# Ordering of the vector engine's Winograd activation sums in the shared `st` scratch of a raw-semaphore two-layer FFN kernel

A Trainium2 kernel in raw Bass, reviewed for correctness before it was run.

## The reference

~~~python
import numpy as np
import jax
import jax.numpy as jnp
def _softmax(x, axis=-1):
    return jax.nn.softmax(x, axis=axis)
def _gelu(x):
    return jax.nn.gelu(x, approximate=True)
def _silu(x):
    return jax.nn.silu(x)
def _sigmoid(x):
    return jax.nn.sigmoid(x)
def _layernorm(x, axis=-1, eps=1e-05):
    m = jnp.mean(x, axis=axis, keepdims=True)
    v = jnp.var(x, axis=axis, keepdims=True)
    return (x - m) / jnp.sqrt(v + eps)
def _scatter_add(tgt, idx, src, axis=0):
    return tgt.at[idx].add(src)
def _segment_sum(src, seg, n):
    return jax.ops.segment_sum(src, seg, n)
kernel_name = 'mk_adaln_ffn_d2_seqx_r4_a31d63'
def setup_inputs(seed: int=0):
    np.random.seed(seed)
    _w = jnp.asarray
    def _rec_inputs():
        import jax
        import jax.numpy as jnp
        _rk = jax.random.key(seed)
        x = -7.109e-05 + 0.9999 * jax.random.normal(jax.random.fold_in(_rk, 1), (32, 64, 1024), jnp.float32)
        _lenS = 64 - jax.random.randint(jax.random.fold_in(_rk, 7), (32,), 0, max(1, 64 // 4) + 1, jnp.int32)
        _lenS2 = 64 - jax.random.randint(jax.random.fold_in(_rk, 8), (32,), 0, max(1, 64 // 4) + 1, jnp.int32)
        itok_B_0_15 = jax.random.randint(jax.random.fold_in(_rk, 11), (32,), 0, 16, jnp.int32)
        return (x, itok_B_0_15)
    x, itok_B_0_15 = _rec_inputs()
    def _L0_cond_setup():
        import jax, jax.numpy as jnp
        import numpy as np
        NUM_CONDITIONS = 16
        IN_CH = 64
        OUT_CH = 64
        B = 64
        T = 1024
        key = jax.random.key(seed)
        k_x, k_w, k_c = jax.random.split(key, 3)
        x = jax.random.normal(k_x, (B, IN_CH, T), dtype=jnp.float32)
        bound = float(np.sqrt(6.0 / IN_CH))
        weights = jax.random.uniform(k_w, (NUM_CONDITIONS, IN_CH, OUT_CH), dtype=jnp.float32, minval=-bound, maxval=bound)
        condition = jax.random.randint(k_c, (B,), 0, NUM_CONDITIONS, dtype=jnp.int64)
        return {'x': x, 'weights': weights, 'condition': condition}
    _L0_cond_all = _L0_cond_setup()
    _L0_cond_in = {k: v for k, v in _L0_cond_all.items() if k in ('weights',)}
    del _L0_cond_all
    def _L0_ffn_setup():
        import jax, jax.numpy as jnp
        import numpy as np
        M = 1024
        K = 1024
        def _make_2to4_mask(key, shape):
            scores = jax.random.normal(key, shape)
            g = scores.reshape(shape[0], shape[1] // 4, 4)
            rank = jnp.argsort(jnp.argsort(-jnp.abs(g), axis=-1), axis=-1)
            return (rank < 2).reshape(shape).astype(jnp.float32)
        key = jax.random.key(seed)
        k_x, k_w12, k_b12, k_w3, k_b3, k_m = jax.random.split(key, 6)
        x = jax.random.normal(k_x, (4, 512, K), dtype=jnp.float32)
        w12_dense = jax.random.normal(k_w12, (2 * M, K), dtype=jnp.float32) * (1.0 / np.sqrt(K))
        mask12 = _make_2to4_mask(k_m, (2 * M, K))
        w12 = w12_dense * mask12
        b12 = jax.random.normal(k_b12, (2 * M,), dtype=jnp.float32) * 0.01
        w3 = jax.random.normal(k_w3, (M, M), dtype=jnp.float32) * (1.0 / np.sqrt(M))
        b3 = jax.random.normal(k_b3, (M,), dtype=jnp.float32) * 0.01
        return {'x': x, 'w12': w12, 'b12': b12, 'w3': w3, 'b3': b3}
    _L0_ffn_all = _L0_ffn_setup()
    _L0_ffn_in = {k: v for k, v in _L0_ffn_all.items() if k in ('w12', 'b12', 'w3', 'b3')}
    del _L0_ffn_all
    def _L1_cond_setup():
        import jax, jax.numpy as jnp
        import numpy as np
        SCALING = 16.0 / 16
        key = jax.random.key(seed)
        k1, k2, k3, k4, k5 = jax.random.split(key, 5)
        B, S, D_IN, D_OUT, R, N_ADPT = (8, 512, 1024, 1024, 16, 16)
        x = jax.random.normal(k1, (B, S, D_IN), dtype=jnp.float32)
        adapter_indices = jax.random.randint(k2, (B,), 0, N_ADPT, dtype=jnp.int32)
        W = jax.random.normal(k3, (D_IN, D_OUT), dtype=jnp.float32) * 0.02
        lora_A = jax.random.normal(k4, (N_ADPT, D_IN, R), dtype=jnp.float32) * 0.02
        lora_B = jax.random.normal(k5, (N_ADPT, R, D_OUT), dtype=jnp.float32) * 0.02
        return {'x': x, 'adapter_indices': adapter_indices, 'W': W, 'lora_A': lora_A, 'lora_B': lora_B}
    _L1_cond_all = _L1_cond_setup()
    _L1_cond_in = {k: v for k, v in _L1_cond_all.items() if k in ('W', 'lora_A', 'lora_B')}
    del _L1_cond_all
    def _L1_ffn_setup():
        import jax, jax.numpy as jnp
        import numpy as np
        import math
        B, S, IN, OUT = (4, 512, 1024, 1024)
        E, R, K = (8, 64, 128)
        SCALE = 64.0 / 64.0
        MULTIPLIER = 1.0
        key = jax.random.key(seed)
        ks = jax.random.split(key, 6)
        return {'x': jax.random.normal(ks[0], (B, S, IN), jnp.float32), 'W_org': jax.random.normal(ks[1], (OUT, IN), jnp.float32) * 0.02, 'lora_down': jax.random.normal(ks[2], (E, IN, R), jnp.float32) * 0.02, 'lora_up': jax.random.normal(ks[3], (E, R, OUT), jnp.float32) * 0.02, 'lora_keys': jax.random.normal(ks[4], (E, K), jnp.float32), 'Wq': jax.random.normal(ks[5], (K, IN), jnp.float32) * 0.02}
    _L1_ffn_all = _L1_ffn_setup()
    _L1_ffn_in = {k: v for k, v in _L1_ffn_all.items() if k in ('W_org', 'lora_down', 'lora_up', 'lora_keys', 'Wq')}
    del _L1_ffn_all
    return {'x': x, 'itok_B_0_15': itok_B_0_15, 'L0_cond_weights': _L0_cond_in['weights'], 'L0_ffn_w12': _L0_ffn_in['w12'], 'L0_ffn_b12': _L0_ffn_in['b12'], 'L0_ffn_w3': _L0_ffn_in['w3'], 'L0_ffn_b3': _L0_ffn_in['b3'], 'L1_cond_W': _L1_cond_in['W'], 'L1_cond_lora_A': _L1_cond_in['lora_A'], 'L1_cond_lora_B': _L1_cond_in['lora_B'], 'L1_ffn_W_org': _L1_ffn_in['W_org'], 'L1_ffn_lora_down': _L1_ffn_in['lora_down'], 'L1_ffn_lora_up': _L1_ffn_in['lora_up'], 'L1_ffn_lora_keys': _L1_ffn_in['lora_keys'], 'L1_ffn_Wq': _L1_ffn_in['Wq']}
def reference(x, itok_B_0_15, L0_cond_weights, L0_ffn_w12, L0_ffn_b12, L0_ffn_w3, L0_ffn_b3, L1_cond_W, L1_cond_lora_A, L1_cond_lora_B, L1_ffn_W_org, L1_ffn_lora_down, L1_ffn_lora_up, L1_ffn_lora_keys, L1_ffn_Wq):
    import jax
    import jax.numpy as jnp
    def _L0_cond_ref(x, weights, condition):
        import jax, jax.numpy as jnp
        import numpy as np
        NUM_CONDITIONS = 16
        IN_CH = 64
        OUT_CH = 64
        B = 64
        T = 1024
        W = weights[condition]
        return jnp.einsum('bct,bcd->bdt', x, W)
    def _L0_ffn_ref(x, w12, b12, w3, b3):
        import jax, jax.numpy as jnp
        import numpy as np
        M = 1024
        K = 1024
        def _make_2to4_mask(key, shape):
            scores = jax.random.normal(key, shape)
            g = scores.reshape(shape[0], shape[1] // 4, 4)
            rank = jnp.argsort(jnp.argsort(-jnp.abs(g), axis=-1), axis=-1)
            return (rank < 2).reshape(shape).astype(jnp.float32)
        x12 = jnp.einsum('bsk,mk->bsm', x, w12) + b12
        x1, x2 = jnp.split(x12, 2, axis=-1)
        x4 = jax.nn.silu(x1) * x2
        return jnp.einsum('bsm,nm->bsn', x4, w3) + b3
    def _L1_cond_ref(x, adapter_indices, W, lora_A, lora_B):
        import jax, jax.numpy as jnp
        import numpy as np
        SCALING = 16.0 / 16
        base_out = jnp.einsum('bsi,io->bso', x, W)
        A = lora_A[adapter_indices]
        Bm = lora_B[adapter_indices]
        xr = jnp.einsum('bsi,bir->bsr', x, A)
        lora_out = jnp.einsum('bsr,bro->bso', xr, Bm)
        return base_out + lora_out * SCALING
    def _L1_ffn_ref(x, W_org, lora_down, lora_up, lora_keys, Wq):
        import jax, jax.numpy as jnp
        import numpy as np
        import math
        B, S, IN, OUT = (4, 512, 1024, 1024)
        E, R, K = (8, 64, 128)
        SCALE = 64.0 / 64.0
        MULTIPLIER = 1.0
        base = jnp.einsum('bsi,oi->bso', x, W_org)
        q = jnp.einsum('bi,ki->bk', x.mean(axis=1), Wq)
        scores = jnp.einsum('bk,ek->be', q, lora_keys) / math.sqrt(K)
        coeffs = jax.nn.softmax(scores, axis=-1)
        h = jnp.einsum('bsi,eir->bser', x, lora_down)
        delta = jnp.einsum('be,bser,ero->bso', coeffs, h, lora_up)
        return base + delta * (SCALE * MULTIPLIER)
    x = x + _L0_ffn_ref(_L0_cond_ref(x, L0_cond_weights, itok_B_0_15), L0_ffn_w12, L0_ffn_b12, L0_ffn_w3, L0_ffn_b3)
    x = x + _L1_ffn_ref(_L1_cond_ref(x, itok_B_0_15, L1_cond_W, L1_cond_lora_A, L1_cond_lora_B), L1_ffn_W_org, L1_ffn_lora_down, L1_ffn_lora_up, L1_ffn_lora_keys, L1_ffn_Wq)
    return x
_drawn_inputs = setup_inputs
def setup_inputs(seed=0):
    import zlib
    import numpy as np
    out = dict(_drawn_inputs(seed))
    spreads = {}
    factors = {'L0_ffn_b12': 7.104, 'L0_ffn_b3': 7.284, 'L1_ffn_lora_keys': 8.0, 'L1_ffn_Wq': 8.0}
    for name, (base, spread) in spreads.items():
        noise = np.random.default_rng([zlib.crc32(name.encode()), seed]).standard_normal(out[name].shape)
        drawn = base * np.exp(spread * noise) if base else spread * noise
        out[name] = jnp.asarray(drawn.astype(out[name].dtype))
    for name, factor in factors.items():
        out[name] = (out[name] * factor).astype(out[name].dtype)
    return out
~~~

## The kernel before

This version failed with a data race:

~~~text
RaceCondition: Single-core race (core 0)
WRITE(st) without proper synchronization with prior op READ(st) which is DVE instruction #21, but this WRITE is only synchronized with DVE instructions through #18.
Prior Instruction I-8121 : DVE TensorTensor wait:S[s_hi_done]>=4 out=[dt.float32r@s_lo_set+2048:[[4096, 128], [1, 2048]]] in=[dt.float32@st_set:[[4096, 128], [1, 2048]], dt.float32@s_hi_set+2048:[[4096, 128], [1, 2048]]] op=AluOpType.subtract  update:S[s_ready]++1
Current Instruction I-8126 : DVE TensorTensor out=[dt.float32@st_set:[[4096, 128], [1, 2048]]] in=[dt.float32@r_set:[[20480, 128], [1, 2048]], dt.float32@r_set+4096:[[20480, 128], [1, 2048]]] op=AluOpType.subtract  update:S[s_made]++1
~~~

Parts that the change does not touch are left out, as marked.

~~~python
from contextlib import ExitStack
import concourse.bass as bass
from concourse import mybir
from concourse.alu_op_type import AluOpType as ALU
F32 = mybir.dt.float32
F32R = mybir.dt.float32r
I32 = mybir.dt.int32
ACT = mybir.ActivationFunctionType
AX_X = mybir.AxisListType.X
P = 128
B, S, D = 32, 64, 1024
K = D // P
HALVES = 2
TOK = B * S // HALVES
TN = 512
TILES = TOK // TN
BT = TN // S
BH = TOK // S
PAIRS = BH // 2
RANK = 16
E, ER = 8, 64
KE = E * ER // P
NCOND = 16
KEY = 128
SCORE_SCALE = 1.0 / (S * KEY ** 0.5)
PRODUCTS = 7
IN_X = (0, 2, 3, 4)
TO_BLOCK = (0, 0, 2, 3, 1, 3, 2)
W11, W12, W21, W22, WE = range(5)
W_OF = (W11, W21, WE, W11, W22, W12, W21)
KINDS = ("up0", "up1", "down", "lin", "expin", "base", "expup")
STAGES = [(h, kind) for h in range(HALVES) for kind in KINDS]
NSTAGE = len(STAGES)
NPAIR = {"expup": 2}
NGROUP = {"expin": 2}
LAST = NSTAGE * PRODUCTS - 1
def np_of(s):
    return NPAIR.get(STAGES[s][1], 4)
def ng_of(s):
    return NGROUP.get(STAGES[s][1], 4)
def stage_of(h, kind):
    return h * len(KINDS) + KINDS.index(kind)
# ... lines 43 to 47 left out
def act_first(n):
    s, i = divmod(n, PRODUCTS)
    kind = STAGES[s][1]
    if kind in ("up0", "up1"):
        if i in (0, 2, 3):
            return [("snap", n, 0)] if i != 2 else [("snap", n, 0)] + [("silu", n - 1, g) for g in groups_of(s, 1)]
# ... lines 54 to 56 left out
def act_second(n):
    s, i = divmod(n, PRODUCTS)
    kind = STAGES[s][1]
    if kind in ("up0", "up1"):
        if i in (0, 2, 3):
            return [("snap", n, 1)]
# ... lines 63 to 69 left out
def dve_part(n, j):
    s, i = divmod(n, PRODUCTS)
    kind = STAGES[s][1]
    if kind in ("up0", "up1"):
        if i in (1, 5, 6):
            return [("add", n, j)]
# ... lines 76 to 81 left out
def dve_post(n):
    s, i = divmod(n, PRODUCTS)
    kind = STAGES[s][1]
    if kind in ("up0", "up1") and i == 6:
        return [("gate", n, g) for g in range(ng_of(s))]
    if kind == "expin":
        return {4: [("scale", n, 0)], 5: [("scale", n, 1)], 6: [("scale", n, 3), ("scale", n, 2)]}.get(i, [])
    return []
GROUP_AT, SNAP_AT, SUM_AT = {}, {}, {}
# ... lines 91 to 101 left out
S_ORDER = {"S1": 1, "S2": 2, "S4": 3, "S3": 4}
def s_at(s, name):
    return 4 * s + S_ORDER[name]
T_ORDER = ("T1", "T2", "T3", "T4")
# ... lines 106 to 108 left out
def build(nc, x_pairs, x_t, idx, cond_t, b_upgate, b_down, lora_a, lora_b, keys_t, wq_t,
          w_up0, w_up1, w_down, w_lin, w_expin, w_base, w_expup, out_t):
    w_dram = {"up0": w_up0, "up1": w_up1, "down": w_down, "lin": w_lin, "expin": w_expin,
              "base": w_base, "expup": w_expup}
    with ExitStack() as ctx:
        def sb(name, shape, dt=F32):
            return ctx.enter_context(nc.sbuf_tensor(name, shape, dt))
        def sem(name):
            return ctx.enter_context(nc.semaphore(name))
# ... lines 118 to 122 left out
        cond_sb = sb("cond_sb", [P, NCOND, S])
        mix = sb("mix", [P, PAIRS, P])
        xr = sb("xr", [P, TILES, TN])
        wq_sb = sb("wq_sb", [P, K * KEY])
# ... lines 127 to 139 left out
        banks = ctx.enter_context(nc.psum_tensor("banks", [P, 8, TN], F32))
# ... lines 141 to 151 left out
        x_loaded = [sem(f"x_loaded{c}") for c in range(4)]
        mixed_full = sem("mixed_full")
        mixed_copied = sem("mixed_copied")
        w_loaded = [sem(f"w_loaded{b}") for b in range(4)]
        t_made = sem("t_made")
        t_hi_done, t_ready = sem("t_hi_done"), sem("t_ready")
        s_made = sem("s_made")
        s_hi_done, s_ready = sem("s_hi_done"), sem("s_ready")
        group_done = sem("group_done")
        snapped, summed = sem("snapped"), sem("summed")
# ... lines 162 to 175 left out
        def act_blocks(s):
            h, kind = STAGES[s]
            if kind == "expup":
                return [r[:, 8 + b // 2, (b % 2) * 2 * TN:(b % 2 + 1) * 2 * TN] for b in range(4)]
            base = first_block(h, kind in ("up0", "up1", "lin"))
            return [r[:, base + b, :] for b in range(4)]
        def out_blocks(s):
            h, kind = STAGES[s]
            p, q = first_block(h, True), first_block(h, False)
            if kind in ("up0", "up1"):
                sub = int(kind[2])
                return [r[:, q + sub, :], None, r[:, q + 2 + sub, :], r[:, 8, :]]
# ... lines 188 to 216 left out
        def wait_block(eng, s, b):
            h, kind = STAGES[s]
            if kind in ("up0", "up1"):
                eng.wait_ge(mixed_copied, h * PAIRS + (PAIRS // 2 if b < 2 else PAIRS))
            elif kind == "down":
                made = phase_of(h, "up0" if b % 2 == 0 else "up1", 4 if b < 2 else 6)
                eng.wait_ge(summed, SUM_AT["gate", made, 3])
            elif kind == "lin":
# ... lines 225 to 242 left out
        def make_mixing(eng, copy, half, blocks):
            with eng.Fori(0, PAIRS // 2) as i:
                for parity, j in blocks:
                    rows = slice(j * S, (j + 1) * S)
# ... lines 247 to 252 left out
        def sync_engine(sp):
            sp.dma_start(idx_sb[:, :], idx).then_inc(idx_loaded, 16)
            def load_w(s, b):
# ... lines 256 to 259 left out
                if s > 0 and b == W22:
                    sp.wait_ge(t_made, tmade_at(s - 1, "T3", 1))
                sp.dma_start(w[:, b, 0:ng_of(s) * np_of(s) * P], w_dram[STAGES[s][1]][b]).then_inc(w_loaded[b], 16)
            def load_x(h, c):
                if c >= 4:
                    sp.wait_ge(mixed_full, h * PAIRS + c - 3)
                elif h > 0:
                    sp.wait_ge(s_ready, phase_of(h - 1, "expup", 5 if c < 2 else 4) + 1)
                sp.dma_start(st[:, c % 4 // 2, c % 2 * D:(c % 2 + 1) * D], x_pairs[h * PAIRS + c]).then_inc(
                    x_loaded[c % 4], 16)
            def load_xres(h, b):
                up = stage_of(h, "up1")
                if b == 3:
                    sp.wait_ge(s_ready, up * PRODUCTS + 6 + 1)
                else:
                    sp.wait_ge(s_made, s_at(up, "S4" if b == 1 else "S3"))
# ... lines 276 to 297 left out
            load_x(0, 3)
            for c in range(4, PAIRS):
                load_x(0, c)
            for b in (W21, W12, W22):
# ... lines 302 to 304 left out
            for s in range(NSTAGE):
                h, kind = STAGES[s]
                if kind == "up1":
                    gather_a(h, 0)
# ... lines 309 to 329 left out
                if kind == "expup" and h + 1 < HALVES:
                    for c in range(4, PAIRS):
                        load_x(h + 1, c)
        def pool_engine(pool):
# ... lines 334 to 369 left out
            for s in range(NSTAGE):
                h, kind = STAGES[s]
                if kind == "lin":
                    pool.wait_ge(b_gathered, (h + 1) * BH * 16)
# ... lines 374 to 376 left out
                if kind == "down" and h + 1 < HALVES:
                    pool.wait_ge(mixed_full, (h + 1) * PAIRS)
                    make_mixing(pool, pool.tensor_copy, h + 1, [(0, 0), (1, 0), (0, 1), (1, 1)])
        def tensor_engine(pe):
# ... lines 381 to 387 left out
            def wait_bank_free(n, g):
                s, i = divmod(n, PRODUCTS)
                h, kind = STAGES[s]
                if kind == "up0" and i < 2:
                    pe.wait_ge(mixed_copied, h * PAIRS + (5, 7)[i] + g // 2)
                elif kind == "expin" and i == 0 or kind == "base" and i == 0 and g < 2:
                    wait_taken(pe, n - PRODUCTS + 4, g)
# ... lines 395 to 410 left out
                i = n % PRODUCTS
                t, col = (1 if i >= 5 else 0), (g if i in (1, 6) else 4 + g) * P
                return pe.matmul(banks[:, bank_of(n, g), :], lora_b_sb[:, t, col:col + P], xr[:, t, :],
                                 start=start, stop=stop, skip_group_check=True)
            def lora_in(h, t, bank):
                s = stage_of(h, "lin")
                pe.wait_ge(a_laid, h * TILES + t + 1)
                wait_taken(pe, s * PRODUCTS - 1, bank - 4)
                for b in (2 * t, 2 * t + 1):
                    wait_block(pe, s, b)
                for k in range(K):
                    x1 = act_blocks(s)[2 * t + k // 4][:, k % 4 * TN:(k % 4 + 1) * TN]
                    last = pe.matmul(banks[:, bank, :], lora_a_sb[:, t, k, :], x1, start=(k == 0), stop=(k == K - 1))
                last.then_inc(xr_full, 1)
            def mixing(h):
                for c in range(PAIRS):
                    bank = 2 * (c % 4)
                    pe.wait_ge(mix_made[0], h * PAIRS + c + 1)
                    pe.wait_ge(mix_made[1 + c % 2], h * (PAIRS // 2) + c // 2 + 1)
                    pe.wait_ge(x_loaded[c % 4], (h * 2 + c // 4 + 1) * 16)
                    if c >= 4:
                        pe.wait_ge(mixed_copied, h * PAIRS + c - 3)
                    elif h > 0:
                        for g in (bank % 4, bank % 4 + 1):
                            wait_taken(pe, phase_of(h - 1, "expup", 4 if bank < 4 else 6), g)
                    out = banks[:, bank:bank + 2, :].rearrange("p a (k m) -> p (a k) m", m=P)
                    x_c = st[:, c % 4 // 2, c % 2 * D:(c % 2 + 1) * D]
                    for k in range(K):
                        last = pe.matmul(out[:, k, :], x_c[:, k * P:(k + 1) * P], mix[:, c, :], start=True, stop=True)
                    last.then_inc(mixed_full, 1)
            def route(h, i):
                if i == 1:
                    pe.wait_ge(wq_loaded, 16)
                    pe.wait_ge(y_summed, (h + 1) * 4)
                    wait_taken(pe, phase_of(h, "lin", 6), 3)
                    for k in range(K):
                        last = pe.matmul(router[:, 0:BH], wq_sb[:, k * P:(k + 1) * P], y_sum[:, k, :],
                                         start=(k == 0), stop=(k == K - 1))
                    last.then_inc(q_full, 1)
                if i == 2:
                    pe.wait_ge(q_copied, h + 1)
                    pe.wait_ge(small_loaded, 48)
                    pe.matmul(router[0:BH, 32:32 + E], q_sb[:, :], keys_sb[:, :],
                              start=True, stop=True).then_inc(scores_full, 1)
                if i == 4:
                    pe.wait_ge(rows_done, h + 1)
                    pe.wait_ge(consts_made, 5)
                    for k in range(KE):
                        rows = coef_rows[:, 2 * k:2 * k + 2, :].rearrange("b e r -> b (e r)")
                        last = pe.matmul(router[:, 64 + k * BH:64 + (k + 1) * BH], rows, ident[:, :],
                                         start=True, stop=True)
                    last.then_inc(coef_full, 1)
            pe.wait_ge(mix_zeroed, 2)
            for n in range(LAST + 1):
                s, i = divmod(n, PRODUCTS)
                h, kind = STAGES[s]
                if kind == "up0" and i == 0:
                    mixing(h)
                if kind == "lin" and i < 2:
                    lora_in(h, i, (4, 7)[i])
                for g in range(ng_of(s)):
                    pe.wait_ge(s_ready, n + 1)
                    pe.wait_ge(t_ready, t_at(n, 0 if g in groups_of(s, 0) else 1))
                    if s > 0 or i > 1 or kind == "up0":
                        wait_bank_free(n, g)
                    out = banks[:, bank_of(n, g), :]
                    lora = kind == "lin" and i in (1, 4, 5, 6)
                    for p in range(np_of(s)):
                        end = p == np_of(s) - 1 and not lora
                        last = product(out, n, g, p, i in (0, 1, 5) and p == 0, end)
                    if lora:
                        pe.wait_ge(xr_ready, h * TILES + (2 if i >= 5 else 1))
                        pe.wait_ge(b_gathered, (h + 1) * BH * 16)
                        if i == 6:
                            pe.wait_ge(b_diffed, h + 1)
                        last = lora_out(n, g, False, True)
                    last.then_inc(group_done, 1)
                if kind == "expin":
                    route(h, i)
        def scalar_engine(act):
            for j in range(2):
                act.dma_start(cond_sb[j * S:(j + 1) * S, :, :], cond_t).then_inc(cond_loaded, 16)
            act.wait_ge(idx_loaded, 16)
            make_mixing(act, act.copy, 0, [(1, 1)])
            def s_split(n):
                s, i = divmod(n, PRODUCTS)
                if n >= 2:
                    act.wait_ge(group_done, group_end(n - 2))
                if i in (0, 1, 6):
                    wait_block(act, s, {0: 0, 1: 1, 6: 3}[i])
                else:
                    act.wait_ge(s_made, s_at(s, {2: "S2", 3: "S1", 4: "S4", 5: "S3"}[i]))
                act.copy(s_hi[:, n % 2, s_range(n)], s_source(n)).then_inc(s_hi_done, 1)
            def t_split(n):
                s, i = divmod(n, PRODUCTS)
                for j in range(2):
                    if n >= 2:
                        act.wait_ge(group_done, group_end(n - 2))
                    if i in (0, 1, 4):
                        act.wait_ge(w_loaded[W_OF[i]], (s + 1) * 16)
                    else:
                        act.wait_ge(t_made, tmade_at(s, {2: "T2", 3: "T1", 5: "T3", 6: "T4"}[i], j))
                    cols = t_range(n, j)
                    act.copy(t_hi[:, n % 2, cols], w[:, W_OF[i], cols]).then_inc(t_hi_done, 1)
            def take(whats):
                for op, n, at in whats:
                    s, i = divmod(n, PRODUCTS)
                    h, kind = STAGES[s]
                    if op == "snap":
                        act.wait_ge(group_done, GROUP_AT[n, groups_of(s, at)[-1]])
                        if kind == "up0" and h > 0 and i in (0, 2):
                            act.wait_ge(stored[TO_BLOCK[i] // 2 * 2], 32)
                        if kind == "up1" and h > 0 and i in (0, 2):
                            act.wait_ge(stored[TO_BLOCK[i] // 2 * 2 + 1], 32)
                        if kind == "up1" and i == 3:
                            act.wait_ge(summed, SUM_AT["gate", n - PRODUCTS + 3, 3])
                        act.copy(half_block(n, at), half_banks(n, at)).then_inc(snapped, 1)
                    else:
                        sub, j = int(kind[2]), (0 if at in groups_of(s, 0) else 1)
                        act.wait_ge(small_loaded, 48)
                        act.wait_ge(summed, SUM_AT["add", n, j])
                        m = sub * 4 + at
                        act.activation(group_block(n, at), group_block(n, at), ACT.Silu,
                                       bias=b_up_sb[:, m:m + 1]).then_inc(snapped, 1)
            def mixing(h):
                for c in range(PAIRS):
                    t = c // (PAIRS // 2)
                    act.wait_ge(mixed_full, h * PAIRS + c + 1)
                    base = first_block(h, True) + 2 * t
                    dst = r[:, base:base + 2, :].rearrange("p a (k n) -> p (a k) n", n=TN)
                    src = banks[:, 2 * (c % 4):2 * (c % 4) + 2, :].rearrange("p a (k m) -> p (a k) m", m=P)
                    act.copy(dst[:, :, c % 4 * P:(c % 4 + 1) * P], src).then_inc(mixed_copied, 1)
                    if c == PAIRS // 2 - 1:
                        s_split(phase_of(h, "up0", 0))
            def lay_a(h, t):
                act.wait_ge(a_gathered, (h * TILES + t + 1) * BT * 16)
                if h > 0 and t == 0:
                    act.wait_ge(group_done, group_end(phase_of(h - 1, "expup", 6)))
                act.copy(lora_a_sb[:, t, :, :].rearrange("p k (b c) -> p k b c", c=RANK),
                         a_raw.rearrange("p (b k c) -> p k b c", k=K, c=RANK)).then_inc(a_laid, 1)
            def store(h, b, j):
                act.wait_ge(summed, SUM_AT["add", phase_of(h, "expup", (1, 4, 6, 5)[b]), j])
                m, t = b % 2, b // 2
                k = m * 4 + 2 * j
                dst = out_t[k:k + 2, :, h * TOK + t * TN:h * TOK + (t + 1) * TN].rearrange("k p n -> p k n")
                src = r[:, first_block(h, True) + b, j * 2 * TN:(j + 1) * 2 * TN].rearrange("p (k n) -> p k n", n=TN)
                act.dma_start(dst, src).then_inc(stored[b], 16)
            t_split(0)
            mixing(0)
            for n in range(LAST + 1):
                s, i = divmod(n, PRODUCTS)
                h, kind = STAGES[s]
                if n > 0:
                    take(act_second(n - 1))
                if n < LAST:
                    if (n + 1) % (len(KINDS) * PRODUCTS):
                        s_split(n + 1)
                    t_split(n + 1)
                if kind == "expin" and i == 3:
                    act.wait_ge(bias_done, h + 1)
                    act.activation(sexp[:, :], router[0:BH, 32:32 + E], ACT.Exp, bias=sbias[:, :],
                                   scale=SCORE_SCALE, accum_out=ssum[:, :]).then_inc(exp_done, 1)
                take(act_first(n))
                if kind == "up1" and i == 5:
                    lay_a(h, 0)
                if kind == "down" and i == 3:
                    lay_a(h, 1)
                if kind == "expup":
                    for b in {3: (0,), 6: (1, 3)}.get(i, ()):
                        store(h, b, 0)
                        store(h, b, 1)
                    if i == 6:
                        store(h, 2, 0)
                        store(h, 2, 1)
                        if h + 1 < HALVES:
                            mixing(h + 1)
            for b in range(4):
                act.wait_ge(stored[b], HALVES * 2 * 16)
        def vector_engine(dve):
            def lo(out, value, hi):
                return dve.tensor_tensor(out, value, hi.bitcast(F32), ALU.subtract)
            dve.memset(mix[0:S, :, S:P], 0.0).then_inc(mix_zeroed, 1)
            dve.memset(mix[S:P, :, 0:S], 0.0).then_inc(mix_zeroed, 1)
            dve.wait_ge(idx_loaded, 16)
            make_mixing(dve, dve.tensor_copy, 0, [(0, 1)])
            def s_split(n):
                dve.wait_ge(s_hi_done, n + 1)
                lo(s_lo[:, n % 2, s_range(n)], s_source(n), s_hi[:, n % 2, s_range(n)]).then_inc(s_ready, 1)
            def t_split(n):
                for j in range(2):
                    cols = t_range(n, j)
                    dve.wait_ge(t_hi_done, t_at(n, j))
                    lo(t_lo[:, n % 2, cols], w[:, W_OF[n % PRODUCTS], cols],
                       t_hi[:, n % 2, cols]).then_inc(t_ready, 1)
            def s_sum(s, name):
                a, n = act_blocks(s), s * PRODUCTS
                lower, upper = st[:, 0, s_range(n)], st[:, 1, s_range(n)]
                if name == "S1":
                    wait_block(dve, s, 2)
                    wait_block(dve, s, 3)
                    dve.tensor_tensor(lower, a[2], a[3], ALU.add).then_inc(s_made, 1)
                elif name == "S2":
                    wait_block(dve, s, 0)
                    dve.wait_ge(s_made, s_at(s, "S1"))
                    dve.tensor_tensor(upper, lower, a[0], ALU.subtract).then_inc(s_made, 1)
                elif name == "S4":
                    wait_block(dve, s, 1)
                    dve.tensor_tensor(upper, a[1], upper, ALU.subtract).then_inc(s_made, 1)
                else:
                    dve.tensor_tensor(lower, a[0], a[2], ALU.subtract).then_inc(s_made, 1)
            def take(whats):
                for op, n, at in whats:
                    s, i = divmod(n, PRODUCTS)
                    h, kind = STAGES[s]
                    if op == "add":
                        dve.wait_ge(group_done, GROUP_AT[n, groups_of(s, at)[-1]])
                        if kind in ("up0", "up1", "lin", "expin"):
                            dve.wait_ge(snapped, SNAP_AT["snap", n - {1: 1, 5: 2, 6: 4}[i], at])
                        elif kind == "down":
                            dve.wait_ge(xres_loaded[TO_BLOCK[i]], (h + 1) * 16)
                        elif i in (1, 5, 6):
                            dve.wait_ge(summed, SUM_AT["add", n - {1: 1, 5: 2, 6: 4}[i], at])
                        dve.tensor_tensor(half_block(n, at), half_banks(n, at), half_block(n, at),
                                          ALU.add).then_inc(summed, 1)
                    elif op == "addb":
                        j = 0 if at in groups_of(s, 0) else 1
                        dve.wait_ge(group_done, GROUP_AT[n, at])
                        if i == 4:
                            dve.wait_ge(xres_loaded[1], (h + 1) * 16)
                            dve.wait_ge(small_loaded, 48)
                        else:
                            dve.wait_ge(summed, SUM_AT["add", n - {1: 1, 5: 2, 6: 4}[i], j])
                            dve.wait_ge(small_loaded, 48)
                        m = TO_BLOCK[i] % 2 * 4 + at
                        dve.scalar_tensor_tensor(out=group_block(n, at), in0=banks[:, bank_of(n, at), :],
                                                 scalar=b_dn_sb[:, m:m + 1], in1=group_block(n, at),
                                                 op0=ALU.add, op1=ALU.add).then_inc(summed, 1)
                    elif op == "gate":
                        sub = int(kind[2])
                        m = K + sub * 4 + at
                        if i == 4:
                            dve.wait_ge(group_done, GROUP_AT[n, at])
                            dve.wait_ge(snapped, SNAP_AT["silu", n - 3, at])
                            up, gate = banks[:, bank_of(n, at), :], group_block(n, at, 0)
                        else:
                            j = 0 if at in groups_of(s, 0) else 1
                            dve.wait_ge(snapped, SNAP_AT["silu", n, at])
                            dve.wait_ge(summed, SUM_AT["add", n - 1, j])
                            up, gate = group_block(n, at, 3), group_block(n, at, 2)
                        dve.wait_ge(small_loaded, 48)
                        dve.scalar_tensor_tensor(out=gate, in0=up, scalar=b_up_sb[:, m:m + 1], in1=gate,
                                                 op0=ALU.add, op1=ALU.mult).then_inc(summed, 1)
                    else:
                        dve.wait_ge(coef_ready, h + 1)
                        made = n // PRODUCTS * PRODUCTS + (1, 4, 6, 5)[at]
                        if at == 1:
                            dve.wait_ge(snapped, SNAP_AT["snap", made, 1])
                        else:
                            dve.wait_ge(summed, SUM_AT["add", made, 1])
                        t, m = at // 2, at % 2
                        block = out_blocks(s)[at].rearrange("p (k b n) -> p k b n", k=2, n=S)
                        by = coef[:, 2 * m:2 * m + 2, t * BT:(t + 1) * BT].unsqueeze(3).to_broadcast([P, 2, BT, S])
                        dve.tensor_tensor(block, block, by, ALU.mult).then_inc(summed, 1)
            def mask_xr(h, t, bank):
                dve.wait_ge(consts_made, 5)
                dve.wait_ge(xr_full, h * TILES + t + 1)
                dve.tensor_tensor(xr[:, t, :].rearrange("p (b n) -> p b n", n=S),
                                  banks[:, bank, :].rearrange("p (b n) -> p b n", n=S),
                                  mask[:, :].unsqueeze(2).to_broadcast([P, BT, S]), ALU.mult).then_inc(xr_ready, 1)
            def sum_y(s, b):
                wait_block(dve, s, b)
                t, m = b // 2, b % 2
                dve.tensor_reduce(y_sum[:, m * 4:(m + 1) * 4, t * BT:(t + 1) * BT],
                                  act_blocks(s)[b].rearrange("p (k b n) -> p k b n", k=4, n=S),
                                  AX_X, ALU.add).then_inc(y_summed, 1)
            def route(h, i):
                if i == 2:
                    dve.wait_ge(q_full, h + 1)
                    dve.tensor_copy(q_sb[:, :], router[:, 0:BH]).then_inc(q_copied, 1)
                if i == 3:
                    dve.wait_ge(scores_full, h + 1)
                    dve.reduce_max(smax[:, :], router[0:BH, 32:32 + E], AX_X).then_inc(max_done, 1)
                    dve.wait_ge(max_done, h + 1)
                    dve.tensor_scalar(sbias[:, :], smax[:, :], -SCORE_SCALE, None, ALU.mult).then_inc(bias_done, 1)
                if i == 4:
                    dve.wait_ge(exp_done, h + 1)
                    dve.reciprocal(sinv[:, :], ssum[:, :]).then_inc(inv_done, 1)
                    dve.wait_ge(inv_done, h + 1)
                    dve.tensor_scalar(coef_rows[:, :, :], sexp[:, :].unsqueeze(2).to_broadcast([BH, E, ER]),
                                      sinv[:, :], None, ALU.mult).then_inc(rows_done, 1)
                if i == 5:
                    dve.wait_ge(coef_full, h + 1)
                    dve.tensor_copy(coef[:, :, :].rearrange("p k b -> p (k b)"),
                                    router[:, 64:64 + KE * BH]).then_inc(coef_ready, 1)
            t_split(0)
            s_split(0)
            for n in range(LAST + 1):
                s, i = divmod(n, PRODUCTS)
                h, kind = STAGES[s]
                if n > 0:
                    take(dve_part(n - 1, 1))
                if kind == "expin":
                    route(h, i)
                if i in (2, 3):
                    s_sum(s, "S4" if i == 2 else "S3")
                if kind == "lin" and i == 0:
                    mask_xr(h, 0, 4)
                if n < LAST:
                    if (n + 1) % (len(KINDS) * PRODUCTS):
                        s_split(n + 1)
                    t_split(n + 1)
                if kind == "lin" and i == 1:
                    mask_xr(h, 1, 7)
                if n > 0:
                    take(dve_post(n - 1))
                if (kind == "lin" and i in (2, 5, 6)) or (kind == "expin" and i == 0):
                    sum_y(stage_of(h, "expin"), {2: 0, 5: 1, 6: 3, 0: 2}[i])
                if i == 0:
                    s_sum(s, "S1")
                    s_sum(s, "S2")
                take(dve_part(n, 0))
                if kind == "expup" and i == 6 and h + 1 < HALVES:
                    take(dve_part(n, 1))
                    s_split(n + 1)
            take(dve_part(LAST, 1))
        with nc.Block() as block:
            @block.sync
            def _(sp):
                sync_engine(sp)
            @block.gpsimd
            def _(pool):
                pool_engine(pool)
            @block.tensor
            def _(pe):
                tensor_engine(pe)
            @block.scalar
            def _(act):
                scalar_engine(act)
            @block.vector
            def _(dve):
                vector_engine(dve)
def kernel(x, itok_B_0_15, L0_cond_weights, L0_ffn_w12, L0_ffn_b12, L0_ffn_w3, L0_ffn_b3,
           L1_cond_W, L1_cond_lora_A, L1_cond_lora_B, L1_ffn_W_org, L1_ffn_lora_down,
           L1_ffn_lora_up, L1_ffn_lora_keys, L1_ffn_Wq):
    import numpy as np
    import concourse.bacc as bacc
    from concourse.bass_utils import run_bass_kernel_spmd
    def blocks(wt, pairs, groups):
        wt = np.asarray(wt).reshape(2, pairs, P, 2, groups, P)
        return wt.transpose(0, 3, 2, 4, 1, 5).reshape(4, P, groups * pairs * P)
    x, itok = np.asarray(x), np.asarray(itok_B_0_15)
    w12 = np.asarray(L0_ffn_w12).T.reshape(D, 2, 2, D // 2)
    b12 = np.asarray(L0_ffn_b12)
    lora_a = np.asarray(L1_cond_lora_A).reshape(NCOND, K, P, RANK).transpose(0, 2, 1, 3)
    ins = {
        "x_pairs": x.reshape(B // 2, P, D),
        "x_t": x.reshape(B * S, K, P).transpose(1, 2, 0),
        "idx": itok.reshape(1, B),
        "cond_t": np.asarray(L0_cond_weights).transpose(1, 0, 2),
        "b_upgate": b12.reshape(2 * K, P).T,
        "b_down": np.asarray(L0_ffn_b3).reshape(K, P).T,
        "lora_a": lora_a.reshape(NCOND, P, K * RANK),
        "lora_b": np.asarray(L1_cond_lora_B),
        "keys_t": np.asarray(L1_ffn_lora_keys).T,
        "wq_t": np.asarray(L1_ffn_Wq).T.reshape(K, P, KEY).transpose(1, 0, 2).reshape(P, K * KEY),
        "w_up0": blocks(w12[:, :, 0].reshape(D, D), 4, 4),
        "w_up1": blocks(w12[:, :, 1].reshape(D, D), 4, 4),
        "w_down": blocks(np.asarray(L0_ffn_w3).T, 4, 4),
        "w_lin": blocks(L1_cond_W, 4, 4),
        "w_expin": blocks(np.asarray(L1_ffn_lora_down).transpose(1, 0, 2).reshape(D, E * ER), 4, 2),
        "w_base": blocks(np.asarray(L1_ffn_W_org).T, 4, 4),
        "w_expup": blocks(np.asarray(L1_ffn_lora_up).reshape(E * ER, D), 2, 4),
    }
    ins = {name: np.ascontiguousarray(a) for name, a in ins.items()}
    nc = bacc.Bacc("TRN2", target_bir_lowering=False, num_devices=1, dynamic_dma_scratch_size=4096)
    args = {name: nc.dram_tensor(name + "_in", a.shape, mybir.dt.from_np(a.dtype), kind="ExternalInput").ap()
            for name, a in ins.items()}
    out_t = nc.dram_tensor("out_t", (K, P, B * S), F32, kind="ExternalOutput").ap()
    build(nc, out_t=out_t, **args)
    r = run_bass_kernel_spmd(nc, [{name + "_in": a for name, a in ins.items()}], core_ids=[0])
    got = np.asarray(r.results[0]["out_t"])
    return np.ascontiguousarray(got.transpose(2, 0, 1).reshape(B, S, D))
~~~

## The change

The kernel runs seven-product Winograd block matmuls with hi/lo fp32r splits. The vector engine forms the activation sums S1 to S4 in the two halves of `st`. The change makes each sum wait until the split that last read its half has retired, using the engine's own `s_ready` count. S1 of an `up0` stage also waits on `mixed_full`, because the mixing step uses the same scratch for the loaded x.

~~~diff
--- before.py
+++ after.py
@@ -607,17 +607,23 @@
                 lower, upper = st[:, 0, s_range(n)], st[:, 1, s_range(n)]
                 if name == "S1":
                     wait_block(dve, s, 2)
                     wait_block(dve, s, 3)
+                    if s > 0:
+                        dve.wait_ge(s_ready, n - PRODUCTS + 5 + 1)
+                    if STAGES[s][1] == "up0":
+                        dve.wait_ge(mixed_full, (STAGES[s][0] + 1) * PAIRS)
                     dve.tensor_tensor(lower, a[2], a[3], ALU.add).then_inc(s_made, 1)
                 elif name == "S2":
                     wait_block(dve, s, 0)
                     dve.wait_ge(s_made, s_at(s, "S1"))
                     dve.tensor_tensor(upper, lower, a[0], ALU.subtract).then_inc(s_made, 1)
                 elif name == "S4":
                     wait_block(dve, s, 1)
+                    dve.wait_ge(s_ready, n + 2 + 1)
                     dve.tensor_tensor(upper, a[1], upper, ALU.subtract).then_inc(s_made, 1)
                 else:
+                    dve.wait_ge(s_ready, n + 3 + 1)
                     dve.tensor_tensor(lower, a[0], a[2], ALU.subtract).then_inc(s_made, 1)
             def take(whats):
                 for op, n, at in whats:
                     s, i = divmod(n, PRODUCTS)
~~~

## The check

The check is the build for the chip, then a run in the instruction-level simulator with its race detector on. The run must end, and the outputs must be finite and agree with the reference within bounds. The ways it can end:

A. it passes
B. a data race: two accesses to the same memory (SBUF, PSUM or DRAM) that nothing orders, a PSUM bank conflict among them
C. a semaphore race: a wait that different increments can meet, or an increment or clear that is not ordered with a wait and can change what the wait sees
D. deadlock or hang: instructions wait on each other for ever, whether the build finds the cycle, the simulator stops, or the run times out
E. NaN or inf turns up in an output or on the way
F. wrong values: finite, but they differ from the reference by more than the check allows
G. a read of memory that was never written or still holds another tile's data, or an access out of bounds
H. the build refuses the kernel: no space, an operand or instruction that the hardware rules do not allow, or a check of the builder such as low-precision accumulation
I. the chip stops the program with an error

## The review, before the run

**The reported race.** S3 of stage 0 overwrote `lower` with no wait on the completion of `s_split(3)`, which reads it. The new `dve.wait_ge(s_ready, n + 3 + 1)` needs s_ready = 4, which `s_split(3)` raises in iteration 2. S3 is issued in iteration 3, so the race is closed and there is no self-deadlock.

**S4.** It overwrites `upper`, last read by `s_split(2)`. The wait is s_ready ≥ n+3, raised in iteration 1 and used in iteration 2. ACT's read of `upper` is covered because that split waited on `s_hi_done`. Safe.

**S1 and S2 across stages.** `lower` was last read by product 5 of the previous stage and `upper` by product 4. `n - PRODUCTS + 5 + 1` covers both, since `s_ready` rises once per product in order. S2 follows S1 through `s_made`. Safe.

**`st` as mixing scratch.** S1 of `up0` waits for `mixed_full` at 8 and then 16, which is exactly eight PE increments per half. PE itself waited on `x_loaded`. `load_x` of the next half waits for splits 5 and 4 of `expup`. Safe.

**Residual loads.** `load_xres` overwrites activation blocks 0, 1 and 2 after `s_made` of S4 or S3, and block 3 after `s_ready` of product 6. Those sums also carry the earlier splits' reads. Safe.

**Split and router buffers.**
- `s_lo` and `t_lo`: ACT waits `group_end(n - 2)` and DVE then waits on the hi count. Safe.
- Router scratch in the second half: `exp_done`, `coef_full` and `scores_full` close the reuse of `sbias`, `sinv`, `coef_rows` and `q_sb`. Safe.

**The seam between the halves deserves the least trust.** The vector loop begins each iteration with `take(dve_part(n - 1, 1))`. At the end of `expup`, i = 6, h = 0 (n = 48) it also runs `take(dve_part(n, 1))` and then `s_split(n + 1)`.

Iteration 49 then starts with `take(dve_part(48, 1))` once more. The arguments are the same and no guard is visible. `dve_part` looks like a pure function of its arguments. Its `expup` branch is among the lines left out, but the call after the loop, `take(dve_part(LAST, 1))`, expects an add there. `take` removes no duplicates. The add for product 48, half 1, therefore appears to be issued twice.

The second add has three consequences:

- **Write against a store.** It writes `half_block(48, 1)`, the upper half of block 2. `store(0, 2, 1)` on ACT needs only the first add's `summed` count before its DMA reads those bytes. DVE never waits on `stored[2]`. Only ACT does, much later, in the `up0` snap of product 2. Nothing orders the DVE write with the DMA read.
- **PSUM.** It reads the banks of product 48's groups 2 and 3. The mixing code releases banks 4 to 7 on product 6, so these should be banks 6 and 7. PE `mixing(1)` takes them at c = 3 and again at c = 7. For c = 7 PE waits only on `mixed_copied` and its inputs. Nothing orders that write with the second DVE read.
- **Counts.** `summed` gains an extra increment. If `SUM_AT` lists each operation once, every `summed` wait in the second half passes one operation early.

The earlier add is needed, because `s_split(49)` depends on mixing, which depends on those banks being taken. The repeat is not needed. The previous run stopped in stage 0, so it never reached this seam.

**Hang.** An extra increment cannot block anything, and every new wait names an increment issued earlier or produced by PE behind DVE work issued earlier. Unlikely.

**Values.** The repeated add would probably land after the store and in a block that is overwritten later, so the detector should object before values matter. The change alters no numerics, shapes or allocations.

Chances: A 0.17, B 0.71, C 0.02, D 0.03, E 0.01, F 0.04, G 0.01, H 0.005, I 0.005.

Forecast: B.

## The result

The version failed with a data race.

~~~text
RaceCondition: Serialization hazard (Pool instruction with Q7 core 4 reading SBUF partitions 64-79 then Pool instruction with Q7 core 0 reading SBUF partitions 64-79): the earlier instruction is Pool instruction #45 and engine Pool is only synchronized with Pool instructions through #41 when the current instruction issues; two Q7 cores both reading, or both writing, the same 16 SBUF partitions at the same time can corrupt data and hang the Pool engine (seen on trn2 hardware). Make the Pool engine wait for the earlier instruction's completion before it issues the current one.
Earlier instruction:
I-944 :  PL TensorTensor wait:S[t_made]>=20 out=[dt.float32@w_set+5120:[[10240, 128], [1, 1024]]] in=[dt.float32@w_set+5120:[[10240, 128], [1, 1024]], dt.float32@w_set+9216:[[10240, 128], [1, 1024]]] op=AluOpType.subtract  update:S[t_made]++1
Current instruction:
I-1031 :  PL TensorCopy out=[dt.float32@mix_set:R[Pool_tmp_1044][[1024, 64], [1, 64]]] in=[dt.float32@cond_sb_set:R[Pool_tmp_1038][[1024, 64], [1, 64]]]  update:S[mix_made1]++1
~~~

## The repair

A later version passed the same check. Against the failing version:

~~~diff
--- before.py
+++ after.py
@@ -370,19 +370,24 @@
             for s in range(NSTAGE):
                 h, kind = STAGES[s]
                 if kind == "lin":
                     pool.wait_ge(b_gathered, (h + 1) * BH * 16)
                     pool.tensor_tensor(lora_b_sb[:, 1, 0:4 * P], lora_b_sb[:, 1, 0:4 * P], lora_b_sb[:, 1, 4 * P:],
                                        ALU.subtract).then_inc(b_diffed, 1)
                 t_sums(s)
                 if kind == "down" and h + 1 < HALVES:
                     pool.wait_ge(mixed_full, (h + 1) * PAIRS)
-                    make_mixing(pool, pool.tensor_copy, h + 1, [(0, 0), (1, 0), (0, 1), (1, 1)])
+                    pool.wait_ge(t_made, tmade_at(s, "T4", 1))
+                    make_mixing(pool, pool.tensor_copy, h + 1, [(0, 0), (1, 0)])
+                    pool.wait_ge(mix_made[0], (h + 2) * PAIRS)
+                    make_mixing(pool, pool.tensor_copy, h + 1, [(0, 1), (1, 1)])
+                    for parity in range(2):
+                        pool.wait_ge(mix_made[1 + parity], (h + 2) * (PAIRS // 2))
         def tensor_engine(pe):
             def product(out, n, g, p, start, stop):
                 slot, at = n % 2, (g * np_of(n // PRODUCTS) + p) * P
                 w_hi, w_lo = t_hi[:, slot, at:at + P], t_lo[:, slot, at:at + P]
                 x_hi, x_lo = s_hi[:, slot, p * TN:(p + 1) * TN], s_lo[:, slot, p * TN:(p + 1) * TN]
                 pe.matmul(out, w_hi, x_hi, start=start, stop=False, skip_group_check=True)
                 pe.matmul(out, w_hi, x_lo, start=False, stop=False, skip_group_check=True)
                 return pe.matmul(out, w_lo, x_hi, start=False, stop=stop, skip_group_check=True)
             def wait_bank_free(n, g):
@@ -707,19 +712,19 @@
                 if i == 5:
                     dve.wait_ge(coef_full, h + 1)
                     dve.tensor_copy(coef[:, :, :].rearrange("p k b -> p (k b)"),
                                     router[:, 64:64 + KE * BH]).then_inc(coef_ready, 1)
             t_split(0)
             s_split(0)
             for n in range(LAST + 1):
                 s, i = divmod(n, PRODUCTS)
                 h, kind = STAGES[s]
-                if n > 0:
+                if n > 0 and not (kind == "up0" and i == 0):
                     take(dve_part(n - 1, 1))
                 if kind == "expin":
                     route(h, i)
                 if i in (2, 3):
                     s_sum(s, "S4" if i == 2 else "S3")
                 if kind == "lin" and i == 0:
                     mask_xr(h, 0, 4)
                 if n < LAST:
                     if (n + 1) % (len(KINDS) * PRODUCTS):
~~~

## Which parts matter

Each of these was run through the same check:

- only the part of the repair at lines 379 to 379 (from `make_mixing(pool, pool.tensor_copy, h + 1, [(0, 0), (1, 0), (0, 1), (1`) of the failing version: failed with a data race ("RaceCondition: Single-core race (core 0) / WRITE(r) without proper synchronization with prior op READ(r) that updates stored2 to 32, but this WRITE only waited on stored2 >= 0. The prior op is SDMA packets on HWDGE queue of Activation (qActDynamicHW) engines 0,1,2,3,4,5,6,7,8,9,10,11,12,13,14,15 (#9 on engine 0). / Prior Instruction I-7467 : ACT DMACopy wait:S[summed]>=94 out=[dt.float32@out_t_set+524800:[[2048, 128], [262144, 2], [1, 512]]] in=[dt.float32@r_set+5120:[[20480, 128], [512, 2], [1, 512]]] queue=qActDynamicHW mode=Copy oob_is_err=True cce_op")
- only the part of the repair at lines 716 to 716 (from `if n > 0:`) of the failing version: failed with a data race, as before

## Why

**The fault.** It lies on the Pool engine, in lines the change did not touch. In the `down` stage of half 0 the Pool loop runs `t_sums(s)`, then `pool.wait_ge(mixed_full, (h + 1) * PAIRS)`, then `make_mixing(pool, pool.tensor_copy, h + 1, [(0, 0), (1, 0), (0, 1), (1, 1)])`. `mixed_full` is raised by PE in the mixing of half 0, so that wait says nothing about the sums that `t_sums(s)` has just issued.

**The earlier instruction.** I-944 subtracts `w_set+9216` from `w_set+5120` over 128 partitions.
- Block width is 2048, so 5120 is block 2 (`W21`), upper half, and 9216 is block 4 (`WE`), upper half.
- Product 6 reads `W21`, and the ACT split waits for T4 there, so I-944 is T4, half 1.
- With two halves for each of four names, `t_made` rises by 8 per stage. The wait for 20 is then 16 plus T1 and T2, in stage 2, which is `down`. The definition of `tmade_at` is left out, so this count is inferred.
- If nothing else lies between, #41 is the instruction that raised `t_made` to 20, and #42 to #45 are the halves of T3 and T4. This matches "only synchronized with Pool instructions through #41".

**The current instruction.** I-1031 copies 64 partitions. By the tool, core 0 reads partitions 64-79, so the copy starts at partition 64. That is `j` = 1 in `rows = slice(j * S, (j + 1) * S)`. Core 4 serves the same partitions in the 128-partition subtract. The two read different tensors, but two cores read one group of 16 partitions with no wait between. The `j` = 0 copies start at partition 0, where, by the same numbering, core and partitions agree with the subtract. The message does not settle which trip of the `Fori` it was.

**The first part of the repair.** It adds `pool.wait_ge(t_made, tmade_at(s, "T4", 1))`, splits the mixing into `j` = 0 and `j` = 1 loops with a wait on `mix_made[0]` between, and waits on both parities at the end. Run alone, it no longer stops on the Pool hazard. The T4 wait addresses the reported pair: Pool waits for I-944 to complete before it issues any copy. This is the remedy the tool names, so it is a cure. The closing waits plausibly cover the mirror case, a `j` = 1 copy followed by the 128-partition subtract on `lora_b_sb` in `lin`. By the tool's core numbering the middle wait is not plainly needed. None of the three was run without the others.

**The second part.** Run alone it fails as before, so it does not remove the reported hazard. It removes a second race that the first part uncovers. `vector_engine` runs `take(dve_part(n, 1))` at n = 48, and iteration 49 runs `take(dve_part(n - 1, 1))` with the same arguments. The guard `not (kind == "up0" and i == 0)` drops the repeat. The message from the first part alone names a read of `r_set+5120`, which is block 2, upper half, in the DMA that raises `stored2` to 32. That is `store(0, 2, 1)`. The printed text does not show the writing instruction, but the address fits the repeated add, and both parts together pass.

**The change itself.** The new DVE waits concern other buffers. The earlier `st` report is gone, and the run stopped at a different fault. Nothing shown ties the Pool hazard to these waits.

## On a chip

Yes for the Pool hazard: the tool message says that such overlapping access can corrupt data and hang the Pool engine, and that it was seen on trn2 hardware. The Trainium skill's "GPSIMD Engine Reference" supports one part of the mechanism, since a core starts its next instruction without waiting for the other cores. It has core k serve partitions 16k to 16k+15 of every instruction, however, so that core 0 reads partitions 64-79 here, and that two reads do harm, rest on the tool message alone. The repeated add could also alter bytes that the output DMA is still reading, which rests on the code.

## The review in hindsight

The letter was right, but the place named was not the one where the check stopped. The review found the repeated add at the seam and its conflict with `store(0, 2, 1)`. The run of the first repair part alone then reported a race on exactly those bytes, so that finding names a genuine second race.

The review rightly noted "The previous run stopped in stage 0, so it never reached this seam." The same stop hid everything later on every engine, and the review did not carry that remark over to Pool. It has no line on ordering between Pool instructions.

The code showed enough for suspicion. `t_sums(s)` is followed by `make_mixing` with only a `mixed_full` wait between, and `rows = slice(j * S, (j + 1) * S)` gives a 64-partition copy starting at partition 64. That core 0 serves partitions 64-79 in such a copy is stated only in the tool message, so the code alone would not have settled the hazard. The review's PSUM claim about the repeated add was not reported by any run.

## What to carry to other kernels

When a run stops at an early race, treat all later code on every engine as unchecked, and look beyond the engine that the report named. On Pool, program order does not order the Q7 cores against each other: where a full-partition instruction and one that starts at another partition have no wait between them, adjacent or not, make Pool wait for the earlier one's completion before it issues the later one, even if they touch different tensors. Where work is pulled ahead of a loop seam, check that the loop's normal place does not issue it again.
